# A change to a kernel

A Trainium2 kernel in raw Bass. Each change is traced through the code before it is run; then its result is given, and at the end why.

## The inputs

The reference program's inputs, by name, type and shape:

~~~text
x: float32 [6250, 64]
src: int32 [200000]
dst: int32 [200000]
edge_attr_32: float32 [200000, 32]
edge_type_4: int32 [200000]
L0_gnn_W: float32 [4, 64, 64]
L0_gnn_b: float32 [4, 64]
L0_gnn_w_ih: float32 [192, 64]
L0_gnn_w_hh: float32 [192, 64]
L0_gnn_b_ih: float32 [192]
L0_gnn_b_hh: float32 [192]
L1_gnn_W: float32 [64, 64]
L1_gnn_a: float32 [1, 128]
L3_gnn_u: float32 [16, 1]
L3_gnn_W1: float32 [97, 128]
L3_gnn_b1: float32 [128]
L3_gnn_W2: float32 [128, 64]
L3_gnn_b2: float32 [64]
~~~

## The kernel

This version passes the check below. Parts that the changes do not touch are left out, as marked.

~~~python
import concourse.bass as bass
from concourse import mybir
from contextlib import ExitStack
from itertools import count
from math import prod
F32 = mybir.dt.float32
BF16 = mybir.dt.bfloat16
F16 = mybir.dt.float16
I32 = mybir.dt.int32
ALU = mybir.AluOpType
ACT = mybir.ActivationFunctionType
AX = mybir.AxisListType
P = 128
N = 6250
NB = 49
NP = NB * P
D = 64
FA = 32
KT = 4
STEPS = 4
E = 200000
EC = 1568
# ... lines 23 to 28 left out
STR = 4
# ... lines 30 to 39 left out
BT = 8
NBT = EC // BT
MW = NB + P
SC = 16
SRT_W = FA + 1
CH = 7
SLAB = 49
NS = EC // SLAB
# ... lines 48 to 53 stand in the diff
        self.eng, self.sem, self.n, self.base = eng, sem, 0, 0
    def __call__(self, ins):
        self.n += 1
        ins.then_inc(self.sem, 1)
        self.eng.wait_ge(self.sem, self.base + self.n)
    def enter(self, i, per):
        self.base, self.n, self.per = self.base + self.n + i * per, 0, per
    def leave(self, base0, turns):
        assert self.n == self.per, (self.n, self.per)
        self.base, self.n = base0 + turns * self.per, 0
def build(nc, x, src, dst, attr, etype, W0, b0, wih, whh, bih, bhh, W1g, a1, u3, W13, b13, W23, b23, out):
# ... lines 65 to 76 left out
    def sems(st, *names):
        made_here = [nc.alloc_semaphore(n) for n in names]
        st.held += made_here
        return made_here
# ... lines 81 to 83 left out
    def sb(st, name, shape, dt=F32):
        return st.enter_context(nc.sbuf_tensor(f"{name}_{next(made)}", shape, dt))
    ps_all = top.enter_context(nc.psum_tensor("ps_all", [P, 8 * 512], F32))
    def bank(b, n=1):
        return ps_all[:, b * 512:(b + n) * 512]
# ... lines 89 to 94 left out
    def later(i, at):
        return not isinstance(i, int) or i >= at
    with top:
        rec_d = nc.dram_tensor("rec_d", (P * W + DUM, 1), I32).ap()
        cnt_d = [nc.dram_tensor(f"cnt{k}_d", (ROWS, 512), F16).ap() for k in range(2)]
        csum_d = nc.dram_tensor("csum_d", (NP, NP), F32).ap()
        xs_d = nc.dram_tensor("xs_d", (XN * P, P), F32).ap()
        srt_d = nc.dram_tensor("srt_d", (ET, SRT_W), F32).ap()
        keys_d = nc.dram_tensor("keys_d", (P, EC), F32).ap()
# ... lines 104 to 109 stand in the diff
        dot_d = nc.dram_tensor("dot_d", (NP,), F32).ap()
        dot3_d = nc.dram_tensor("dot3_d", (3, NP), BF16).ap()
        iota = sb(top, "iota", [P, P])
        ident = sb(top, "ident", [P, P])
        tri = sb(top, "tri", [P, P])
        ones = sb(top, "ones", [P, P])
# ... lines 116 to 118 left out
        with ExitStack() as rank:
            posI2 = sb(rank, "posI2", [P, EC], I32)
            srcF = sb(rank, "srcF", [P, EC])
            sF = sb(rank, "sF", [P, EC])
            dF = sb(rank, "dF", [P, EC])
            lF = sb(rank, "lF", [P, EC])
            payI = sb(rank, "payI", [P, EC], I32)
            trash = sb(rank, "trash", [P, EC])
            trash2 = sb(rank, "trash2", [P, EC])
            triB = sb(rank, "triB", [P, P])
            identb = sb(rank, "identb", [P, P], BF16)
            S = [sb(rank, f"S{h}", [P, BT, NB], BF16) for h in range(2)]
# ... lines 131 to 136 stand in the diff
                dve.tensor_tensor(M[h][:, :, 0:NB], across(iota[:, 0:NB], BT), along(dF[:, cols], NB), ALU.is_equal)
                return dve.tensor_tensor(M[h][:, :, NB:MW], across(iota[:, :], BT), along(lF[:, cols], P), ALU.is_equal)
            with Phase() as ph:
                (s_c, s_m, s_ld, s_df, s_def, s_v, s_z) = sems(
                    ph, *("a_" + n for n in ("const", "memset", "load", "defaults", "stored", "dve", "zeroed")))
                srcI = sb(ph, "srcI", [P, EC], I32)
# ... lines 143 to 152 left out
                def _(pool):
# ... lines 154 to 160 left out
                    pool.memset(ident[:, :], 0.0).then_inc(s_z, 1)
# ... lines 162 to 168 left out
                def _(sp):
                    sp.wait_ge(s_m, 3)
                    for tile, a in ((srcI, src), (dstI, dst), (etI, etype)):
                        sp.dma_start(tile[0:P - 1, :], a[0:(P - 1) * EC].rearrange("(p c) -> p c", c=EC)).then_inc(s_ld, 16)
                        sp.dma_start(tile[P - 1:P, 0:TAIL], a[(P - 1) * EC:E].rearrange("(p c) -> p c", p=1)).then_inc(s_ld, 16)
# ... lines 174 to 182 left out
                def _(dve):
# ... lines 184 to 197 left out
                    dve.tensor_copy(lF[:, :], t1[:, :])
                    link(dve.scalar_tensor_tensor(t2[:, :], etI[:, :], float(P), t2[:, :], ALU.mult, ALU.add))
                    dve.scalar_tensor_tensor(payI[:, :], t1[:, :], 512.0, t2[:, :], ALU.mult, ALU.add)
                    dve.scalar_tensor_tensor(trash[:, :], ioC[:, :], float(P * W), flag[:, :], ALU.add, ALU.mult)
                    link(dve.scalar_tensor_tensor(trash2[:, :], ioC[:, :], float(E), flag[:, :], ALU.add, ALU.mult))
            with Phase() as ph:
# ... lines 204 to 209 stand in the diff
                zero = sb(ph, "zero", [P, 256])
                OH = sb(ph, "OH", [NB, TW])
                win = sb(ph, "win", [P, 32])
                six = sb(ph, "six", [P, 1])
                cnt = sb(ph, "cnt", [NB, NB])
                cntI = sb(ph, "cntI", [NB, NB], I32)
# ... lines 216 to 220 left out
                st2 = sb(ph, "st2", [NB, P])
                G = sb(ph, "G", [NB, 100])
# ... lines 223 to 227 left out
                ioW = E1[0:NB, :, :].rearrange("s c k -> s (c k)")
                sd = sb(ph, "sd", [P, 32, 2])
                (wsel, nsel, val, jj, j15, sst, q1, same, main, last, xs, xi, f1, f2, blk) = (
                    sb(ph, n, [P, 32]) for n in ("wsel", "nsel", "val", "jj", "j15", "sst", "q1", "same", "main", "last",
                                                 "xs", "xi", "f1", "f2", "blk"))
                (i1, i2, destI) = (sb(ph, n, [P, 32], I32) for n in ("i1", "i2", "destI"))
# ... lines 234 to 239 stand in the diff
                @block.gpsimd
                def _(pool):
                    pool.iota(ioW, [[1, TW]], base=0, channel_multiplier=0,
                              allow_small_or_imprecise_dtypes=True).then_inc(s_c, 1)
                    pool.iota(win[:, :], [[1, 32]], base=0, channel_multiplier=32,
                              allow_small_or_imprecise_dtypes=True).then_inc(s_c, 1)
                    pool.iota(six[:, :], [[1, 1]], base=0, channel_multiplier=1,
# ... lines 247 to 252 stand in the diff
                    sp.wait_ge(s_wr, 32)
                @block.vector
                def _(dve):
                    link = Chain(dve, s_v)
                    link(dve.memset(zero[:, :], 0.0))
                    for h in range(2):
                        marks(dve, h, h * BT).then_inc(s_mk[h], 1)
                    with dve.Fori(1, NBT // 2) as i:
                        for h in range(2):
                            dve.wait_ge(s_us[h], i)
                            marks(dve, h, i * (2 * BT) + h * BT).then_inc(s_mk[h], 1)
                    dve.wait_ge(s_kp[0], NBT // 2)
                    dve.wait_ge(s_kp[1], NBT // 2)
# ... lines 266 to 277 left out
                    link(dve.tensor_tensor(st2[:, :], st2[:, :], h2[:, :], ALU.subtract))
                    dve.wait_ge(s_st, 1)
                    link(dve.tensor_copy(rst[:, 0:2], psH[0:NB, 200:202]))
                    link(dve.tensor_tensor(rst[:, 2:3], rst[:, 0:1], rs[:, 0:1], ALU.add))
                    dve.tensor_scalar(G[:, 0:NB], exs[:, :], rst[:, 0:1], None, ALU.add)
                    dve.tensor_copy(G[:, NB:2 * NB], nw[:, :])
# ... lines 284 to 291 stand in the diff
                    wv = GT[:, 0:32, 0:NB]
                    nv = GT[:, 0:32, NB:2 * NB]
                    dve.memset(le[:, :, NB:NB + 1], 0.0)
                    dve.wait_ge(s_gt, 1)
                    link(dve.tensor_tensor(le[:, :, 0:NB], wv, along(win[:, :], NB), ALU.is_le))
                    dve.tensor_reduce(f1[:, :], le[:, :, 0:NB], AX.X, ALU.add)
# ... lines 298 to 361 left out
                @block.tensor
                def _(pe):
                    def counted(i, h):
                        pe.wait_ge(s_mk[h], i + 1)
                        if later(i, 1):
                            pe.wait_ge(s_kp[h], i)
# ... lines 368 to 373 stand in the diff
                        for h in range(2):
                            counted(i, h)
                    pe.wait_ge(s_ps, 1)
                    pe.matmul(psH[0:NB, 200:202], tri[0:NB, 0:NB], rs[:, :], start=True, stop=True,
                              skip_group_check=True).then_inc(s_st, 1)
                    pe.wait_ge(s_G, 1)
# ... lines 380 to 386 left out
                    pe.matmul(psH[:, 204:205], tri[:, :], tot[:, :], start=True, stop=True,
                              skip_group_check=True).then_inc(s_xo, 1)
                    pe.wait_ge(s_gt, 1)
                    pe.transpose(bank(1)[:, 0:NB], st2[:, :], ident[0:NB, 0:NB])
                    pe.transpose(bank(1)[:, 64:64 + NB], h2[:, :], ident[0:NB, 0:NB])
                    pe.wait_ge(s_ex, 32)
                    for k in range(2):
                        for c in range(32):
                            mm = pe.matmul(psH[0:1, 208 + k * P:208 + (k + 1) * P], sd[:, c, k:k + 1], E1[:, c, :],
                                           start=c == 0, stop=c == 31, skip_group_check=True)
# ... lines 397 to 402 stand in the diff
                            act.sem_inc(s_tick, 1)
                            act.activation(hist[:, bass.ds(i * 2 + h, 1), :].rearrange("s a c -> s (a c)"), psC[h],
                                           ACT.Copy).then_inc(s_kp[h], 1)
                    act.wait_ge(s_bt, 1)
                    for b in range(7):
                        n = 2 if b == 6 else 5
                        cp = act.activation(GT[:, b * 5:b * 5 + n, :], psT[:, b, 0:n * 100].rearrange("p (c k) -> p c k", k=100),
                                            ACT.Copy)
                    cp.then_inc(s_gt, 1)
            with Phase() as ph:
# ... lines 413 to 428 stand in the diff
                ps2 = sb(ph, "ps2", [P, BT])
                S += [sb(ph, f"S{h}", [P, BT, NB], BF16) for h in (2, 3)]
# ... lines 431 to 445 stand in the diff
                    sp.wait_ge(s_pd, 16)
                def column(j):
                    at = (j % 2) * MW
# ... lines 449 to 503 stand in the diff
                        batch(0, b, False)
                    with pe.Fori(1, NBT // 4 - 1) as i:
                        for b in range(4):
                            batch(i, b, False)
                    for b in range(4):
# ... lines 509 to 546 stand in the diff
                        for j in range(half * 4, half * 4 + 4):
                            q = column(j)
                            to = pq[half][:, j % 4, :]
                            dve.scalar_tensor_tensor(to[:, 0:NB], q[:, 0:NB], 1.0, M[b][:, j, 0:NB], ALU.mult, ALU.mult,
                                                     accum_out=rr[h][:, j, 0:1])
                            last = dve.scalar_tensor_tensor(to[:, NB:MW], q[:, NB:MW], 1.0, M[b][:, j, NB:MW], ALU.mult,
                                                            ALU.mult, accum_out=rr[h][:, j, 1:2])
                        last.then_inc(s_prod, 1)
                    def placed(i, b):
# ... lines 556 to 558 left out
                        dve.wait_ge(s_prod, (i * 4 + b) * 2 + 2)
# ... lines 560 to 563 left out
                        link(dve.scalar_tensor_tensor(ps2[:, :], lo[:, :], float(W), trash[:, cols], ALU.mult, ALU.add))
                        if later(i, 1):
                            dve.wait_ge(s_sc[b], i * (16 * BT))
                        dve.tensor_tensor(posS[b][:, :], hi[:, :], ps2[:, :], ALU.add)
                        dve.tensor_copy(payS[b][:, :], payI[:, cols]).then_inc(s_pos[b], 1)
                    def batch(i, b, ahead, final):
# ... lines 570 to 577 stand in the diff
                            based(1 - h)
                            dve.wait_ge(s_G, i * 4 + b + 2)
                            earlier(1 - h)
# ... lines 581 to 588 stand in the diff
                        batch(0, b, True, False)
                    n0 = link.base + link.n
                    with dve.Fori(1, NBT // 4 - 1) as i:
                        link.enter(i - 1, 4 * PER)
                        for b in range(4):
                            batch(i, b, True, False)
# ... lines 595 to 598 left out
                def _(pool):
                    with pool.Fori(0, NBT // 4) as i:
                        for c in range(2):
                            pool.wait_ge(s_pos[2 * c], i + 1)
                            pool.wait_ge(s_pos[2 * c + 1], i + 1)
                            pool.sem_inc(s_tick, 1)
# ... lines 605 to 608 left out
                    for b in range(4):
                        pool.wait_ge(s_sc[b], 16 * BT * (NBT // 4))
        with Phase() as ph:
            s_sd = sems(ph, "d_marks0", "d_marks1")
            s_mk = sems(ph, *(f"d_keys{q}" for q in range(STR)))
            s_mm = sems(ph, *(f"d_counted{q}" for q in range(STR)))
            s_ev = sems(ph, *(f"d_kept{q}" for q in range(STR)))
            s_even = sems(ph, *(f"d_even{k}" for k in range(4 * STR)))
            s_odd = dma_sems(*(f"d_odd{k}" for k in range(4 * STR)))
            (s_tick, s_ld, s_v, s_c) = sems(ph, *("d_" + n for n in ("tick", "load", "dve", "const")))
# ... lines 619 to 637 left out
            def _(dve):
# ... lines 639 to 649 left out
                def marks(i, u, free):
                    h = u % 2
                    w = i * 4 + u
                    if free is not None:
                        for q in range(STR):
                            dve.wait_ge(s_mm[q], free)
                    dve.tensor_tensor(Sw[h][:, :, :], across(ioH[:, 0:P], STR),
                                      slV[:, :, bass.ds(w, 1)].broadcast_to((P, STR, P)), ALU.is_equal).then_inc(s_sd[h], 1)
                    dve.tensor_tensor(Dw[h][:, :, :], across(idH[:, :], STR),
                                      smV[:, :, bass.ds(w, 1)].broadcast_to((P, STR, P)), ALU.mult).then_inc(s_sd[h], 1)
                    for q in range(STR):
                        dve.tensor_scalar(Kw[q][h][:, :], ioH[:, :], kkT[:, bass.ds(i * 4 + (q * SW + u), 1)], None,
                                          ALU.is_equal).then_inc(s_mk[q], 1)
# ... lines 663 to 668 left out
            def _(act):
                def turn(i, u):
                    for q in range(STR):
# ... lines 672 to 675 left out
                        act.activation(R[q][u][:, :], ps[q][u % 2], ACT.Copy).then_inc(s_ev[q], 1)
# ... lines 677 to 682 left out
            def _(pe):
                pe.wait_ge(s_v, STR)
                def turn(i, u):
                    h = u % 2
                    pe.wait_ge(s_sd[h], i * 4 + (u // 2 * 2 + 2))
                    for q in range(STR):
                        pe.wait_ge(s_mk[q], i * 4 + (u + 1))
# ... lines 690 to 702 left out
            def stores(eng, kind, half, done):
                with eng.Fori(0, IT) as i:
# ... lines 705 to 709 left out
                    for u in range(4):
                        for q in range(STR):
                            eng.wait_ge(s_ev[q], i * 4 + (u + 1))
                            eng.dma_start(cnt_d[half][bass.ds(to[q][u], HP, step=QP), :],
                                          R[q][u][half:P:2, :]).then_inc(done[q * 4 + u], 16)
            @block.sync
            def _(sp):
                sp.dma_start(rec[:, :], rec_d[0:P * W, :].rearrange("(p w) a -> p (w a)", p=P)).then_inc(s_ld, 16)
                sp.dma_start(smF[:, :], same_d[0:W].rearrange("(a n) -> a n", a=1).broadcast_to((P, W))).then_inc(s_ld, 16)
# ... lines 719 to 754 left out
        class Scans:
            def __init__(self, st, lo, hi):
                self.lo, self.hi = lo, hi
                (self.s_us, self.s_pv) = sems(st, "k_used", "k_before")
                self.s_in = sems(st, "k_slab0", "k_slab1")
                self.s_wr = sems(st, "k_stored0", "k_stored1")
# ... lines 761 to 770 left out
            def pool_load(self, pool, i, k):
                pool.dma_start(self.slab[k][:, :, :], self.sv[:, bass.ds(i * SLAB, SLAB), :]).then_inc(self.s_in[k], 16)
# ... lines 773 to 796 left out
            def quarter(self, dve, link, i, per, n, k):
# ... lines 798 to 813 left out
                if k == 3:
                    link(sc)
                    link(dve.tensor_copy(state[:, :], res[:, SLAB - 1, :]))
                    dve.sem_inc(self.s_us, 1)
        class Sorted:
            def __init__(self, st, lo, hi, added):
# ... lines 820 to 822 left out
                self.s_own = sems(st, "q_rows0", "q_rows1")
                (self.s_st, self.s_tick) = sems(st, "q_cleared", "q_tick")
# ... lines 825 to 838 left out
            def more(self, pool, n):
                rows, cols = [nc.values_load_multi_w_load_instructions(
# ... lines 841 to 846 left out
            def pool(self, pool):
# ... lines 848 to 853 left out
                def group(i, k, full, follow):
                    pool.wait_ge(self.s_ft[k], got(i, full))
                    pool.sem_inc(self.s_tick, 1)
# ... lines 857 to 859 left out
                    pool.sem_inc(self.s_tick, 1)
# ... lines 861 to 893 left out
        with l0:
# ... lines 895 to 901 left out
            with Phase() as ph:
                (s_ld, s_v, s_var, s_dev, s_z, s_tp, s_f, s_tr, s_cp, s_p0, s_r1, s_p1, s_cst) = sems(
# ... lines 904 to 907 left out
                S = sb(ph, "S", [P, NB, 2 * D])
# ... lines 909 to 916 left out
                def _(pool):
# ... lines 918 to 920 left out
                    pool.memset(S[:, :, 0:D], 0.0).then_inc(s_z, 1)
# ... lines 922 to 957 left out
                def _(act):
                    norm_act(act, tiles, s_var, s_dev)
                    act.wait_ge(s_f, 1)
                    act.activation(H3[0][:, :, 0:D], feat, ACT.Copy).then_inc(s_p0, 1)
                    for i in range(NL):
                        act.wait_ge(s_tr, i + 1)
                        act.activation(AGH[:, i * LOT * P:(i + 1) * LOT * P].rearrange("p (k m) -> p k m", m=P),
                                       pst[i % 2][:, 0:LOT, :], ACT.Copy).then_inc(s_cp, 1)
                        if i == 2:
                            act.wait_ge(s_r1, 1)
                            act.activation(H3[0][:, :, D:2 * D], rest[:, :, :], ACT.Copy).then_inc(s_p1, 1)
                @block.vector
                def _(dve):
# ... lines 971 to 975 left out
                    dve.sem_inc(s_f, 1)
                    dve.wait_ge(s_tp, 1)
                    dve.tensor_copy(Wg[:, :].rearrange("p (k m) -> p k m", k=2), psw[:, 0:2, :])
                    for u in range(2):
                        rows = slice(u * D, (u + 1) * D)
# ... lines 981 to 984 left out
                    dve.sem_inc(s_r1, 1)
                    dve.wait_ge(s_p1, 1)
                    dve.tensor_tensor(H3[0][:, :, 2 * D:3 * D], rest[:, :, :], H3[0][:, :, D:2 * D], ALU.subtract)
            def gnn_step(st):
                first, final = st == 0, st == STEPS - 1
                lots = {0: (0, 17, None), 1: (17, 34, (0, 56)), 2: (34, 49, (56, XN))}.get(st)
                Hc, Hn = H3[st % 2], H3[(st + 1) % 2]
                with Phase() as ph:
                    t = f"f{st}_"
                    s_ld = sems(ph, *(t + f"load{b}" for b in range(4)))
                    s_us = sems(ph, *(t + f"used{b}" for b in range(4)))
                    (s_b, s_hx, s_xm, s_xa, s_xt, s_xd, s_ax, s_T, s_agg, s_gt, s_sig, s_tt, s_tan, s_h, s_tr, s_p0, s_r1,
                     s_p1, s_p2, s_hl, s_tick, s_v) = sems(ph, *(t + n for n in (
# ... lines 998 to 1012 left out
                    if first:
                        s_cs, s_bb, s_xs, s_bz = sems(ph, t + "summed", t + "bias", t + "xsummed", t + "cleared")
                        s_co = sems(ph, t + "sumout0", t + "sumout1")
                        s_xo = sems(ph, t + "xout0", t + "xout1")
                        s_bo = sems(ph, t + "biasout0", t + "biasout1")
# ... lines 1018 to 1025 left out
                    if st == 2:
                        (s_bd,) = sems(ph, t + "bounds")
# ... lines 1028 to 1041 left out
                    def _(sp):
                        if not first:
                            sp.dma_start(AGH[0:D, :], base_d).then_inc(s_b, 16)
                        def load(i, u, ch):
# ... lines 1046 to 1050 left out
                            sp.sem_inc(s_tick, 1)
                            for half in range(2):
                                if isinstance(i, int) and i * BODY + u == LASTG:
                                    sp.dma_start(C[b][half:P:2, :, 0, :],
                                                 cv5[half][:, LASTG, ch * CH:(ch + 1) * CH, 0, :]).then_inc(s_ld[b], 16)
# ... lines 1056 to 1059 left out
                        def summed(i, u, ch):
                            k = u * CH + ch
                            sp.wait_ge(s_cs, i * (BODY * CH) + (k + 1))
                            sp.sem_inc(s_tick, 1)
# ... lines 1064 to 1066 left out
                        def biased(i, u):
                            sp.wait_ge(s_bb, i * BODY + (u + 1))
                            sp.sem_inc(s_tick, 1)
                            w = P * (1 if isinstance(i, int) and i * BODY + u == LASTG else 2)
                            sp.dma_start(base_d[:, bass.ds((i * BODY + u) * 256, w)], bb[u % 2][:, 0:w]).then_inc(s_bo[u % 2], 16)
# ... lines 1072 to 1083 left out
                        def extra(e):
                            if e >= 4:
                                sp.wait_ge(s_xm, CH * (e - 3))
                                sp.sem_inc(s_tick, 1)
                            for half in range(2):
                                sp.dma_start(C[e % 4][half:P:2, :, :, :].rearrange("p s d n -> p (s d n)"),
                                             xv[half][:, e * 2 * CH * 512:(e + 1) * 2 * CH * 512]).then_inc(s_ld[e % 4], 16)
                        def extra_out(y):
                            sp.wait_ge(s_xs, y + 1)
                            sp.sem_inc(s_tick, 1)
# ... lines 1094 to 1118 left out
                    def _(pool):
                        for y in range(XN // 2):
# ... lines 1121 to 1125 left out
                            if y >= 2:
                                pool.wait_ge(s_xm, y - 1)
                                pool.sem_inc(s_tick, 1)
# ... lines 1129 to 1141 left out
                    def _(pe):
                        def counted(y):
# ... lines 1144 to 1198 left out
                        def msgs(i, u):
# ... lines 1200 to 1213 left out
                            mm.then_inc(s_T, 1)
# ... lines 1215 to 1225 left out
                        def turned(i, u):
                            g = i * BODY + u
                            pe.wait_ge(s_h, g + 1)
                            if later(g, 1):
                                pe.wait_ge(s_p2, g)
                            for d in range(pairs(g)):
                                mm = pe.transpose(psTr[:, d, :], GH[u % 2][:, d * P:(d + 1) * P], ident[:, :])
                            mm.then_inc(s_tr, 1)
# ... lines 1234 to 1253 left out
                    def _(act):
                        if first:
                            act.wait_ge(s_bz, 1)
                        for y in range(XN // 2):
# ... lines 1258 to 1264 left out
                            act.activation(AXs[k][:, :], acc[k], ACT.Copy).then_inc(s_xa, 1)
                        act.wait_ge(s_xt, XN // 2)
                        def post(i, u):
# ... lines 1268 to 1273 left out
                            if later(g, 2):
                                act.wait_ge(s_T, g - 1)
                            if first:
                                act.activation(CX[u % 2][0:nu * D, :], psC[u % 2][0:nu * D, :], ACT.Copy)
                            act.activation(AXs[u % 2][0:nu * D, :], acc[u % 2][0:nu * D, :], ACT.Copy).then_inc(s_ax, 1)
                            h = AGH[hi, bass.ds(g * 256, w)]
                            if later(g, 2):
                                act.wait_ge(s_tr, g - 1)
                                act.sem_inc(s_tick, 1)
                            act.activation(GH[u % 2][hi, 0:w], h, ACT.Copy).then_inc(s_hl, 1)
# ... lines 1284 to 1289 left out
                            if not final:
                                act.wait_ge(s_h, g + 1)
                                act.sem_inc(s_tick, 1)
# ... lines 1293 to 1295 left out
                                act.activation(Hn[:, blocks, 0:D], psTr[:, 0:nu, D:2 * D], ACT.Copy).then_inc(s_p0, 1)
                                act.wait_ge(s_r1, g + 1)
                                act.activation(Hn[:, blocks, D:2 * D], r1[:, 0:nu, :], ACT.Copy).then_inc(s_p1, 1)
# ... lines 1299 to 1305 left out
                    def _(dve):
                        link = Chain(dve, s_v)
                        def extra(y):
                            k, e, j = y % 2, y // CH, y % CH
                            if first:
# ... lines 1311 to 1317 left out
                                dve.sem_inc(s_xs, 1)
# ... lines 1319 to 1328 left out
                            dve.sem_inc(s_xd, 1)
                        if first:
# ... lines 1331 to 1333 left out
                            dve.sem_inc(s_bz, 1)
                        else:
                            dve.wait_ge(s_b, 16)
# ... lines 1337 to 1339 left out
                        def summed(i, u, ch):
# ... lines 1341 to 1350 left out
                            half = c2[:, :, 0:nu, :].rearrange("p s d n -> p (s d) n") if nu == 2 else c2[:, :, 0, :]
# ... lines 1352 to 1354 left out
                            dve.sem_inc(s_cs, 1)
                        def agg(i, u):
# ... lines 1357 to 1359 left out
                            dve.wait_ge(s_T, g + 1)
                            if first:
# ... lines 1362 to 1364 left out
                                dve.sem_inc(s_bb, 1)
# ... lines 1366 to 1384 left out
                        def rest(i, u):
# ... lines 1386 to 1393 left out
                            dve.tensor_tensor(r1[:, 0:nu, :], psTr[:, 0:nu, D:2 * D], Hn[:, blocks, 0:D],
                                              ALU.subtract).then_inc(s_r1, 1)
                            dve.wait_ge(s_p1, g + 1)
                            dve.tensor_tensor(Hn[:, blocks, 2 * D:3 * D], r1[:, 0:nu, :], Hn[:, blocks, D:2 * D],
                                              ALU.subtract).then_inc(s_p2, 1)
# ... lines 1399 to 1458 left out
        with ExitStack() as late:
            H = sb(late, "H", [P, NB, D])
            a_s = sb(late, "a_s", [P, 2, NB])
            with Phase() as ph:
                (s_tail, s_turn, s_rows, s_back, s_car) = sems(ph, *("l_" + n for n in ("tails", "turned3", "rows", "back", "carries")))
                (s_ld, s_z, s_v, s_var, s_dev, s_tp, s_w, s_in, s_t, s_c, s_h, s_hc, s_dt, s_row, s_cut, s_dot) = sems(
                    ph, *("l_" + n for n in ("load", "zero", "dve", "var", "dev", "turned", "weights", "staged", "turned2",
                                             "sbuf", "products", "copied", "dots", "dotrows", "dotparts", "dotsout")))
                S = sb(ph, "S", [P, NB, 2 * D])
# ... lines 1468 to 1487 left out
                def _(pool):
                    pool.memset(raw[:, :], 0.0).then_inc(s_z, 1)
                    pool.memset(S[:, :, 0:D], 0.0).then_inc(s_z, 1)
# ... lines 1491 to 1503 left out
                def _(pe):
                    pe.wait_ge(s_tail, 1)
                    pe.transpose(pc[0:2 * FA, 0:P], state[:, :], ident[:, :])
                    pe.transpose(pc[0:2 * FA, P:2 * P], contE[:, :], ident[:, :]).then_inc(s_turn, 1)
# ... lines 1508 to 1512 left out
                    for i in range(NL):
# ... lines 1514 to 1524 left out
                        if i == 1:
                            pe.wait_ge(s_rows, 1)
                            pe.transpose(pc[:, 2 * P:2 * P + 2 * FA], carryR[:, 0:P],
                                         ident[0:2 * FA, 0:2 * FA]).then_inc(s_back, 1)
                    pe.wait_ge(s_dt, 1)
                    pe.transpose(psw[0:NB, 0:P], a_s[:, 1, :], ident[:, :]).then_inc(s_row, 1)
                @block.scalar
                def _(act):
                    norm_act(act, tiles, s_var, s_dev)
                    for i in range(NL):
# ... lines 1535 to 1537 left out
                        act.activation(stT[:, i % 2, :, :], pst[i % 2][:, 0:LOT, :], ACT.Copy).then_inc(s_c, 1)
                @block.vector
                def _(dve):
                    link = Chain(dve, s_v)
                    dve.tensor_copy(contE[:, :], whole[:, 0:1].broadcast_to((P, 2 * FA))).then_inc(s_tail, 1)
                    norm_dve(dve, link, S[:, :, D:2 * D], tiles, s_var, s_dev)
                    dve.sem_inc(s_in, 1)
# ... lines 1545 to 1557 left out
                    dve.sem_inc(s_rows, 1)
# ... lines 1559 to 1569 left out
                    dve.sem_inc(s_dt, 1)
# ... lines 1571 to 1577 left out
                    dve.sem_inc(s_cut, 1)
# ... lines 1579 to 1610 left out
            with Phase() as ph:
                s_ld = sems(ph, *(f"n_load{k}" for k in range(4)))
                (s_rd, s_one, s_clr, s_v, s_b, s_r, s_u, s_e, s_pr, s_hd, s_mm, s_m, s_x, s_o, s_tn, s_on) = sems(
# ... lines 1614 to 1640 left out
                def _(sp):
                    sp.dma_start(ad[:, :], dot_d.rearrange("(a n) -> a n", a=1).broadcast_to((P, NP))).then_inc(s_rd, 16)
                    for g in range(3):
                        at, to = piece(5 * g).start, piece(min(5 * g + 4, NU - 1)).stop
                        sp.dma_start(ad3[32 * g:32 * g + 3, 0:to - at], dot3_d[:, at:to]).then_inc(s_rd, 16)
# ... lines 1646 to 1650 left out
                def _(dve):
# ... lines 1652 to 1656 left out
                    dve.wait_ge(s_rd, 64)
# ... lines 1658 to 1661 left out
                    def largest(s):
# ... lines 1663 to 1670 left out
                        dve.scalar_tensor_tensor(bias[s % 2][:, :], a_s[:, 0, s:s + 1], 0.2, lk[:, :], ALU.mult,
                                                 ALU.add).then_inc(s_b, 1)
# ... lines 1673 to 1695 left out
                def _(act):
                    def positive(n):
                        s, k = divmod(n, NU)
                        if k == 0:
                            act.wait_ge(s_b, s + 1)
# ... lines 1701 to 1704 left out
                        act.activation(room[k % 2], ad[:, piece(k)], ACT.Relu, bias=as8[:, s:s + 1],
                                       scale=0.8).then_inc(s_r, 1)
# ... lines 1707 to 1722 left out
                def _(pe):
# ... lines 1724 to 1727 left out
                    for s in range(NB + 1):
                        for k in range(NU):
                            if s < NB:
                                pe.wait_ge(s_r, s * NU + k + 1)
                                rows, cols = parts3(k)
                                pe.matmul(room[k % 2], ones3[rows, :], ad3[rows, cols], start=False, stop=True,
                                          skip_group_check=True).then_inc(s_u, 1)
# ... lines 1735 to 1745 left out
            with Phase() as ph:
# ... lines 1747 to 1847 left out
                def _(pe):
                    def perceptron(j):
                        n, part = divmod(j, 3)
# ... lines 1851 to 1901 left out
~~~

## The check

Each version is built for the chip and then run in the instruction-level simulator with its race detector on. The run must end, and the outputs must be finite and agree with the reference within bounds. A version can fail by a data race, a semaphore race, a deadlock, NaN or inf, wrong values, a read of memory that it has not written, or a refusal by the build. The simulator fills memory that was never written with NaN and refuses most reads of bytes that still belong to an earlier tile.

## Change 1, to the kernel above

~~~diff
--- before.py
+++ after.py
@@ -48,6 +48,8 @@
 LOT = 7
 NL = NB // LOT
 HALF = 25 * P
+RB = (EC + P - 1) // P
+KB = D + NB
 assert W >= NB * NB + ET // P and SW % 4 == 0 and NBT % 4 == 0 and EC % SC == 0 and TAIL % SC == 0
 class Chain:
     def __init__(self, eng, sem):
@@ -104,6 +106,7 @@
         pos_d = nc.dram_tensor("pos_d", (P, EC), I32).ap()
         seg_d = nc.dram_tensor("seg_d", (ET, 2 * FA), F32).ap()
         car_d = nc.dram_tensor("car_d", (P, 2 * FA), F32).ap()
+        row_d = nc.dram_tensor("row_d", (RB * P * P,), BF16).ap()
         same_d = nc.dram_tensor("same_d", (TW,), F32).ap()
         dest_d = nc.dram_tensor("dest_d", (TW,), I32).ap()
         base_d = nc.dram_tensor("base_d", (D, NP), F32).ap()
@@ -131,6 +134,7 @@
             M = [sb(rank, f"M{h}", [P, BT, MW], BF16) for h in range(2)]
             base = sb(rank, "base", [NB, MW], I32)
             hist = sb(rank, "hist", [NB, NBT, MW], F16)
+            lane, times, less = (sb(rank, n, [KB, 1]) for n in ("lane", "times", "less"))
             def marks(dve, h, at):
                 cols = bass.ds(at, BT)
                 dve.tensor_tensor(S[h][:, :, :], across(iota[:, 0:NB], BT), along(sF[:, cols], NB), ALU.is_equal)
@@ -204,6 +208,7 @@
                 s_mk = sems(ph, "b_marks0", "b_marks1")
                 s_us = sems(ph, "b_used0", "b_used1")
                 s_kp = sems(ph, "b_kept0", "b_kept1")
+                (s_rt, s_rc, s_rd) = sems(ph, *("b_" + n for n in ("rowsturned", "rowscopied", "rowsout")))
                 (s_tick, s_v, s_ps, s_st, s_G, s_oh, s_bt, s_gt, s_tt, s_xo, s_ex, s_xe, s_tab, s_wr, s_c) = sems(
                     ph, *("b_" + n for n in ("tick", "dve", "sums", "starts", "rows", "reached", "looked", "looksb",
                                              "totals", "offsets", "extras", "extrasps", "tables", "stored", "const")))
@@ -234,6 +239,8 @@
                 tot = sb(ph, "tot", [P, 1])
                 psH = bank(0)
                 psC = [bank(1 + h)[0:NB, 0:MW] for h in range(2)]
+                rowS = sb(ph, "rowS", [P, RB, P], BF16)
+                isHi = sb(ph, "isHi", [KB, 1])
                 total = sb(ph, "total", [NB, MW])
                 psT = bank(1, 7).rearrange("p (b n) -> p b n", b=7)
                 block = ph.enter_context(nc.Block())
@@ -247,6 +254,9 @@
                               allow_small_or_imprecise_dtypes=True).then_inc(s_c, 1)
                 @block.sync
                 def _(sp):
+                    sp.wait_ge(s_rc, 4)
+                    sp.dma_start(row_d.rearrange("(b c p) -> c b p", c=P, p=P), rowS[:, :, :]).then_inc(s_rd, 16)
+                    sp.wait_ge(s_rd, 16)
                     sp.wait_ge(s_tab, 1)
                     sp.dma_start(same_d.rearrange("(p c) -> p c", p=P), same[:, :]).then_inc(s_wr, 16)
                     sp.dma_start(dest_d.rearrange("(p c) -> p c", p=P), destI[:, :]).then_inc(s_wr, 16)
@@ -284,8 +294,12 @@
                     dve.tensor_copy(G[:, 98:99], six[0:NB, :])
                     dve.memset(G[:, 99:100], 1.0)
                     link(dve.tensor_scalar(st2[:, :], st2[:, :], rst[:, 1:2], None, ALU.add))
-                    dve.tensor_scalar(base[:, 0:NB], G[:, 0:NB], float(P), None, ALU.mult)
-                    dve.tensor_copy(base[:, NB:MW], st2[:, :]).then_inc(s_G, 1)
+                    dve.tensor_scalar(base[:, 0:NB], G[:, 0:NB], float(P), 1024.0, ALU.mult, ALU.add)
+                    dve.tensor_scalar(base[:, NB:MW], st2[:, :], 1024.0, None, ALU.add).then_inc(s_G, 1)
+                    link(dve.tensor_scalar(isHi[:, :], six[0:KB, :], float(D), None, ALU.is_ge))
+                    dve.scalar_tensor_tensor(lane[:, :], isHi[:, :], -float(D), six[0:KB, :], ALU.mult, ALU.add)
+                    dve.tensor_scalar(times[:, :], isHi[:, :], 2047.0, 1.0, ALU.mult, ALU.add)
+                    dve.tensor_scalar(less[:, :], isHi[:, :], -1024.0, 1024.0, ALU.mult, ALU.add)
                     link(dve.tensor_scalar(OH[:, :], ioW, rst[:, 0:1], None, ALU.is_ge))
                     dve.scalar_tensor_tensor(OH[:, :], ioW, rst[:, 2:3], OH[:, :], ALU.is_lt,
                                              ALU.mult).then_inc(s_oh, 1)
@@ -368,6 +382,11 @@
                         for j in range(BT):
                             mm = pe.matmul(psC[h], S[h][:, j, :], M[h][:, j, :], start=j == 0, stop=j == BT - 1)
                         mm.then_inc(s_us[h], 1)
+                    for b in range(RB):
+                        n = min(P, EC - b * P)
+                        mm = pe.transpose(bank(3 + b // 4)[0:n, b % 4 * P:(b % 4 + 1) * P], sF[:, b * P:b * P + n], ident[:, :])
+                        if b % 4 == 3 or b == RB - 1:
+                            mm.then_inc(s_rt, 1)
                     for h in range(2):
                         counted(0, h)
                     with pe.Fori(1, NBT // 2) as i:
@@ -397,6 +416,12 @@
                     mm.then_inc(s_xe, 1)
                 @block.scalar
                 def _(act):
+                    for k in range(4):
+                        act.wait_ge(s_rt, k + 1)
+                        n = 4 if k < 3 else 1
+                        m = P if k < 3 else EC - 12 * P
+                        act.activation(rowS[0:m, k * 4:k * 4 + n, :],
+                                       bank(3 + k)[0:m, 0:n * P].rearrange("p (b e) -> p b e", e=P), ACT.Copy).then_inc(s_rc, 1)
                     with act.Fori(0, NBT // 2) as i:
                         for h in range(2):
                             act.wait_ge(s_us[h], i + 1)
@@ -413,16 +438,16 @@
                 s_mk = sems(ph, *(f"c_marks{k}" for k in range(4)))
                 s_pos = sems(ph, *(f"c_placed{k}" for k in range(4)))
                 s_sc = dma_sems(*(f"c_scattered{k}" for k in range(4)))
-                (s_tick, s_v, s_b, s_T, s_sT, s_G, s_Gm, s_pre, s_hist, s_Q, s_prod) = sems(
-                    ph, *("c_" + n for n in ("tick", "dve", "base", "turned", "turnsb", "equal", "earlier", "counts",
-                                             "counted", "looked", "read")))
-                sT = [sb(ph, f"sT{h}", [NB, BT, P], BF16) for h in range(2)]
-                sK = [sb(ph, f"sK{h}", [NB, BT, P], BF16) for h in range(2)]
+                s_rk = sems(ph, *(f"c_rows{k}" for k in range(4)))
+                (s_tick, s_v, s_b, s_sT, s_G, s_Gm, s_pa, s_pb, s_ha, s_hb, s_Q, s_prod) = sems(
+                    ph, *("c_" + n for n in ("tick", "dve", "base", "turned", "equal", "earlier", "counts0", "counts1",
+                                             "counted0", "counted1", "looked", "read")))
+                rk = [sb(ph, f"rk{k}", [KB, BT * P], BF16) for k in range(4)]
+                sT = [sb(ph, f"sT{k}", [KB, BT, P], BF16) for k in range(4)]
                 Gm = [sb(ph, f"Gm{h}", [P, BT, P], BF16) for h in range(2)]
-                part = [sb(ph, f"part{k}", [NB, MW], I32) for k in range(2)]
-                lo16 = [sb(ph, f"lo16{h}", [NB, MW], F16) for h in range(2)]
-                hi16 = [sb(ph, f"hi16{h}", [NB, MW], F16) for h in range(2)]
-                pre = [sb(ph, f"pre{h}", [NB, MW], F16) for h in range(2)]
+                part = sb(ph, "part", [KB, MW], I32)
+                lohi = [sb(ph, f"lohi{h}", [KB, MW], F16) for h in range(2)]
+                pre = [None] + [sb(ph, f"pre{j}", [KB, MW], F16) for j in range(1, BT)]
                 pq = [sb(ph, f"pq{h}", [P, 4, MW]) for h in range(2)]
                 rr = [sb(ph, f"rr{h}", [P, BT, 2]) for h in range(2)]
                 (lo, hi, rI) = (sb(ph, n, [P, BT], I32) for n in ("lo", "hi", "rI"))
@@ -431,15 +456,25 @@
                 M += [sb(ph, f"M{h}", [P, BT, MW], BF16) for h in (2, 3)]
                 posS = [sb(ph, f"posS{k}", [P, BT], I32) for k in range(4)]
                 payS = [sb(ph, f"payS{k}", [P, BT], I32) for k in range(4)]
-                psT = bank(0).bitcast(BF16).rearrange("p (k e) -> p k e", e=P)
                 psG = bank(1, 2).rearrange("p (k e) -> p k e", e=P)
                 psQ = [bank(3 + 2 * h, 2).rearrange("p (b n) -> p b n", b=2) for h in range(2)]
-                psH = bank(7)[0:NB, 0:MW]
+                psH = [bank(b)[0:KB, 0:MW] for b in (7, 0)]
                 (s_kd, s_pd) = dma_sems("c_keys", "c_ranks")
                 block = ph.enter_context(nc.Block())
                 @block.sync
                 def _(sp):
                     sp.dma_start(keys_d, srcF[:, :]).then_inc(s_kd, 16)
+                    def rows(u, b):
+                        sp.dma_start(rk[b][:, :].rearrange("p (a e) -> p a e", a=1),
+                                     row_d.rearrange("(a u e) -> a u e", a=1, e=BT * P)[:, bass.ds(u, 1), :].broadcast_to(
+                                         (KB, 1, BT * P))).then_inc(s_rk[b], 16)
+                    for b in range(4):
+                        rows(b, b)
+                    with sp.Fori(1, NBT // 4) as i:
+                        for b in range(4):
+                            sp.wait_ge(s_sT, i * 4 + (b - 3))
+                            sp.sem_inc(s_tick, 1)
+                            rows(i * 4 + b, b)
                     sp.wait_ge(s_pos[3], NBT // 4)
                     sp.dma_start(pos_d, posI2[:, :]).then_inc(s_pd, 16)
                     sp.wait_ge(s_kd, 16)
@@ -449,55 +484,62 @@
                     return psQ[j // 4][:, (j % 4) // 2, at:at + MW]
                 @block.tensor
                 def _(pe):
-                    def turned(m):
+                    def equal(b):
                         for j in range(BT):
-                            mm = pe.transpose(psT[0:NB, j, :], S[m][:, j, :], identb[:, :])
-                        mm.then_inc(s_T, 1)
-                    def equal(h):
-                        for j in range(BT):
-                            mm = pe.matmul(psG[:, j, :], sT[h][:, j, :], sT[h][:, j, :], start=True, stop=True)
+                            mm = pe.matmul(psG[:, j, :], sT[b][0:NB, j, :], sT[b][0:NB, j, :], start=True, stop=True)
                         mm.then_inc(s_G, 1)
-                    def looked(i, b, h, half):
-                        n = i * 4 + b
-                        if half == 0:
-                            pe.wait_ge(s_b, n + 1)
-                            if later(i, 1) or b:
-                                pe.wait_ge(s_pre, n * (BT - 1))
-                            pe.sem_inc(s_tick, 1)
-                            pe.matmul(psH, identb[0:NB, 0:NB], lo16[h][:, :], start=True, stop=True)
-                        for j in range(half * 4, half * 4 + 4):
-                            before = lo16[h] if j == 0 else pre[j % 2]
-                            if j:
-                                pe.wait_ge(s_pre, n * (BT - 1) + j)
-                            if j < BT - 1:
-                                pe.matmul(psH, S[b][:, j, :], M[b][:, j, :], start=False, stop=True,
-                                          skip_group_check=True).then_inc(s_hist, 1)
-                            pe.matmul(column(j), sT[h][:, j, :], before[:, :], start=True, stop=False, skip_group_check=True)
-                            pe.matmul(column(j), sK[h][:, j, :], hi16[h][:, :], start=False, stop=False,
-                                      skip_group_check=True)
-                            mm = pe.matmul(column(j), Gm[h][:, j, :], M[b][:, j, :], start=False, stop=True,
-                                           skip_group_check=True)
-                        mm.then_inc(s_Q, 1)
+                    def based(k, h):
+                        pe.matmul(psH[k], identb[0:KB, 0:KB], lohi[h][:, :], start=True, stop=True)
+                    def tallied(k, b, j):
+                        return pe.matmul(psH[k][0:NB, :], S[b][:, j, :], M[b][:, j, :], start=False, stop=True,
+                                         skip_group_check=True)
+                    def looked(b, h, j):
+                        pe.matmul(column(j), sT[b][:, j, :], (pre[j] if j else lohi[h])[:, :], start=True, stop=False,
+                                  skip_group_check=True)
+                        return pe.matmul(column(j), Gm[h][:, j, :], M[b][:, j, :], start=False, stop=True,
+                                         skip_group_check=True)
                     def batch(i, b, final):
                         n = i * 4 + b
                         h = b % 2
-                        if not final:
-                            pe.wait_ge(s_mk[(b + 1) % 4], i + (b + 1) // 4 + 1)
-                            pe.wait_ge(s_sT, n + 1)
-                            pe.sem_inc(s_tick, 1)
-                            turned((b + 1) % 4)
+                        pe.wait_ge(s_mk[b], i + 1)
+                        pe.wait_ge(s_b, n + 1)
+                        if later(i, 1) or b:
+                            pe.wait_ge(s_pa, n * 3)
+                            pe.wait_ge(s_pb, n * 4)
+                        pe.sem_inc(s_tick, 1)
+                        based(0, h)
+                        tallied(0, b, 0).then_inc(s_ha, 1)
+                        based(1, h)
+                        for j in range(4):
+                            mm = tallied(1, b, j)
+                        mm.then_inc(s_hb, 1)
                         pe.wait_ge(s_Gm, n + 1)
                         if later(i, 1) or b:
                             pe.wait_ge(s_prod, n * 2 - 1)
-                        looked(i, b, h, 0)
+                        looked(b, h, 0)
+                        pe.wait_ge(s_pa, n * 3 + 1)
+                        tallied(0, b, 1).then_inc(s_ha, 1)
+                        looked(b, h, 1)
+                        pe.wait_ge(s_pb, n * 4 + 1)
+                        tallied(1, b, 4).then_inc(s_hb, 1)
+                        pe.wait_ge(s_pa, n * 3 + 2)
+                        tallied(0, b, 2).then_inc(s_ha, 1)
+                        looked(b, h, 2)
+                        pe.wait_ge(s_pb, n * 4 + 2)
+                        tallied(1, b, 5).then_inc(s_hb, 1)
+                        pe.wait_ge(s_pa, n * 3 + 3)
+                        looked(b, h, 3).then_inc(s_Q, 1)
+                        pe.wait_ge(s_pb, n * 4 + 3)
+                        tallied(1, b, 6).then_inc(s_hb, 1)
                         if not final:
                             pe.wait_ge(s_sT, n + 2)
-                            equal(1 - h)
+                            equal((b + 1) % 4)
                         if later(i, 1) or b:
                             pe.wait_ge(s_prod, n * 2)
-                        looked(i, b, h, 1)
-                    pe.wait_ge(s_mk[0], 1)
-                    turned(0)
+                        for j in range(4, 7):
+                            looked(b, h, j)
+                        pe.wait_ge(s_pb, n * 4 + 4)
+                        looked(b, h, 7).then_inc(s_Q, 1)
                     pe.wait_ge(s_sT, 1)
                     equal(0)
                     for b in range(4):
@@ -509,38 +551,35 @@
                         batch(NBT // 4 - 1, b, b == 3)
                 @block.scalar
                 def _(act):
-                    def copied(h):
-                        act.activation(sT[h][:, :, :], psT[0:NB, :, :], ACT.Copy)
-                        act.activation(sK[h][:, :, :], psT[0:NB, :, :], ACT.Copy, scale=1024.0).then_inc(s_sT, 1)
-                    def batch(i, b, final):
-                        h = b % 2
+                    def batch(i, b):
                         n = i * 4 + b
-                        for j in range(1, BT):
-                            act.wait_ge(s_hist, n * (BT - 1) + j)
-                            act.activation(pre[j % 2][:, :], psH, ACT.Copy).then_inc(s_pre, 1)
-                            if j == 2 and not final:
-                                act.wait_ge(s_T, n + 2)
-                                copied(1 - h)
-                    act.wait_ge(s_T, 1)
-                    copied(0)
+                        for k, j in ((0, 1), (1, 4), (0, 2), (1, 5), (0, 3), (1, 6), (1, 7)):
+                            if k == 0:
+                                act.wait_ge(s_ha, n * 3 + j)
+                            else:
+                                act.wait_ge(s_hb, n * 4 + (j - 3))
+                            act.activation(pre[j][:, :], psH[k], ACT.Copy).then_inc((s_pa, s_pb)[k], 1)
                     for b in range(4):
-                        batch(0, b, False)
-                    with act.Fori(1, NBT // 4 - 1) as i:
+                        batch(0, b)
+                    with act.Fori(1, NBT // 4) as i:
                         for b in range(4):
-                            batch(i, b, False)
-                    for b in range(4):
-                        batch(NBT // 4 - 1, b, b == 3)
+                            batch(i, b)
                 @block.vector
                 def _(dve):
                     link = Chain(dve, s_v)
+                    link(dve.memset(part[:, :], 0))
                     PER = 2 + 3
+                    def marked(i, b):
+                        marks(dve, b, i * (4 * BT) + b * BT).then_inc(s_mk[b], 1)
+                        dve.wait_ge(s_rk[b], i * 16 + 16)
+                        dve.tensor_scalar(sT[b][:, :, :].rearrange("p k e -> p (k e)"), rk[b][:, :], lane[:, 0:1], times[:, 0:1],
+                                          ALU.is_equal, ALU.mult).then_inc(s_sT, 1)
                     def earlier(h):
                         dve.tensor_tensor(Gm[h][:, :, :], psG[:, :, :], across(tri[:, :], BT), ALU.mult).then_inc(s_Gm, 1)
                     def based(h):
-                        dve.tensor_scalar(part[0][:, :], base[:, :], 1023, None, ALU.bitwise_and)
-                        link(dve.tensor_scalar(part[1][:, :], base[:, :], 10, None, ALU.arith_shift_right))
-                        dve.tensor_copy(lo16[h][:, :], part[0][:, :])
-                        dve.tensor_copy(hi16[h][:, :], part[1][:, :]).then_inc(s_b, 1)
+                        dve.tensor_scalar(part[0:NB, :], base[:, :], 2047, None, ALU.bitwise_and)
+                        link(dve.tensor_scalar(part[D:KB, :], base[:, :], 11, None, ALU.arith_shift_right))
+                        dve.tensor_scalar(lohi[h][:, :], part[:, :], less[:, 0:1], None, ALU.subtract).then_inc(s_b, 1)
                     def read(i, b, half):
                         h = b % 2
                         dve.wait_ge(s_Q, (i * 4 + b) * 2 + half + 1)
@@ -570,8 +609,7 @@
                         h = b % 2
                         read(i, b, 0)
                         if ahead:
-                            m = (b + 2) % 4
-                            marks(dve, m, i * (4 * BT) + (b + 2) * BT).then_inc(s_mk[m], 1)
+                            marked(i + (b + 2) // 4, (b + 2) % 4)
                         if not final:
                             unit = hist[:, bass.ds(i * 4 + b, 1), :].rearrange("s a c -> s (a c)")
                             link(dve.tensor_tensor(base[:, :], base[:, :], unit, ALU.add))
@@ -581,8 +619,8 @@
                         read(i, b, 1)
                         placed(i, b)
                     based(0)
-                    for h in range(2):
-                        marks(dve, h, h * BT).then_inc(s_mk[h], 1)
+                    for b in range(2):
+                        marked(0, b)
                     dve.wait_ge(s_G, 1)
                     earlier(0)
                     for b in range(4):
~~~

### Trace

1. Hunks in order.
- Constants: `RB` = 13, `KB` = 113.
- New DRAM `row_d`, 13·128·128 bf16.
- New `lane`, `times`, `less` [113, 1].
- Phase b semaphores `s_rt`, `s_rc`, `s_rd`; tiles `rowS` [128, 13, 128] bf16, `isHi`.
- SP: stores `rowS` into `row_d`.
- DVE: `base` gains 1024; fills `isHi`, `lane`, `times`, `less`.
- PE: 13 transposes of `sF` into banks 3 to 6.
- ACT: four copies of those banks into `rowS`.
- Phase c: `s_rk`, `s_pa`, `s_pb`, `s_ha`, `s_hb`; tiles `rk`, `sT` (four, 113 rows), `part`, `lohi`, `pre[1..7]`; `psT`, `sK` go; `psH` becomes banks 7 and 0.
- SP: broadcast loads of `row_d` into `rk[b]`.
- PE, ACT, DVE `batch` rewritten; `marked` and `based` on DVE.

2. Transposes. `n = min(P, EC - b * P)`: b = 0..11 give 128; b = 12 gives 1568 − 1536 = 32. Block 12 lands in `bank(6)[0:32, 0:128]`. `s_rt` rises at b = 3, 7, 11, 12, four in all; matmuls complete in program order, as the Trainium skill page "TensorE: Matmul & The Clock Gate" states, so each increment covers its bank. Each output fits a bank, fp32 in and out. `sF` and `ident` come from phase a. Do banks 3 to 6 clash with `psT = bank(1, 7)`? PE writes them only after `pe.wait_ge(s_G, 1)`, which follows DVE's waits on `s_kp`, raised by later ACT instructions than the four copies. The banks are free by then.

3. ACT copies. k = 0, 1, 2: `n = 4`, `m = P`, writing `rowS[0:128, 0:12, :]`. k = 3: `n = 1`, `m = EC - 12 * P` = 32, writing `rowS[0:32, 12:13, :]`. Each waits on `s_rt` ≥ k + 1 and reads only what PE wrote. Written under the name `rowS`: blocks 0..11 whole, and 32 partitions of block 12.

4. The store. `sp.wait_ge(s_rc, 4)` orders it after all copies. The source is `rowS[:, :, :]`, all 128 partitions and all 13 blocks. Who writes `rowS[32:128, 12, :]`? `rowS` is allocated by this diff and appears in three places: the allocation, the ACT copy, the DMA. The left-out lines belong to the passing version, which has no such name. The only memsets printed in the phase are on `zero`, `G` and `le`. So 96 partitions × 256 bytes are read by the DMA with no write under this tensor. The space either was never written or held a tile of phase a (`srcI` and its neighbours were allocated at the same point of the stack and freed). A DMA's read of such bytes, never written or an earlier tile's, is refused by the simulator. This holds on every schedule, as soon as `s_rc` reaches 4.

5. If those bytes were merely NaN-filled and the DMA went through: they land at `row_d` elements from (12·128 + 32)·128 = 200704 on. Phase c loads rows u = 0..195 of 1024 elements, ending at 196·1024 = 200704. The tail is never loaded, so no NaN would reach compute. The fault is the read itself, not its value.

6. DVE constants. `six` is an iota over partitions; its shown arguments are base 0, multiplier 1. `isHi` = partition ≥ 64, linked before use. `lane` = p or p − 64, `times` = 1 or 2048, `less` = 1024 or 0. `six` is already read two lines above. They live in the `rank` stack and cross the phase barrier. Rows 49..63 have `lane` 49..63, which no source block equals provided `sF` is below 49; the line that writes `sF` is left out.

7. DVE `based`. `part` is zeroed and linked. `part[0:NB]` = base & 2047, `part[64:113]` = base >> 11, an output start at partition 64 with 49 partitions from an input at partition 0; the Trainium skill does not say this is refused for a single-input instruction. `link` on the second instruction precedes the subtraction. Values: low = (base' & 2047) − 1024 in [−1024, 1023]; high·2048 + low = base' − 1024, the old base. Adding at most 7·128 = 896 keeps low under 1920, exact in fp16. Rows 49..63 hold −1024 and meet zeros in `sT`. The arithmetic closes.

8. `rk` loads. Prologue u = 0..3. Trip i, slot b waits `s_sT` ≥ 4i + b − 3: i = 1, b = 0 gives 1, the `marked` of batch 0, which read `rk[0]`. i = 48, b = 3 gives 192, the `marked` of batch 191, then loads u = 195. DVE waits `s_rk[b]` ≥ 16i + 16, one DMA per slot in flight because the next load needs that `marked`. `row_d` is complete through `sp.wait_ge(s_rd, 16)` in phase b. Row u, element k·128 + e is `sF[e, 8u + k]`, as needed.

9. `sT[b]` and `S[b]` reuse. `marked` for batch n + 2 comes after `read(i, b, 0)`, which waits `s_Q` ≥ 2n + 1. The slot's previous user is batch n − 2, whose PE reads precede that increment. Closed by `dve.wait_ge(s_Q, ...)`.

10. PE against ACT. Per batch `s_ha` rises 3 (tallies 0, 1, 2) and `s_hb` 4 (group 0..3, then 4, 5, 6). ACT waits 3n + j and 4n + j − 3 and raises `s_pa` 3, `s_pb` 4. Each further tally into bank 7 waits `s_pa` 3n + 1, 3n + 2; into bank 0 `s_pb` 4n + 1..3; the next `based` waits 3n and 4n. No PE write overlaps an ACT read of a bank. `looked(j)` for j = 1, 2, 3 follows `s_pa` 3n + j; j = 4..6 follow `s_pb` 4n + 3; j = 7 waits 4n + 4. Overwriting `pre[j]` in batch n + 1 needs `s_ha` or `s_hb` from a PE instruction after all batch n reads. For n = 195: 588 and 784, matching ACT's totals.

11. Accumulation bits. `based(k, h)` has `start=True` over partitions 0..112, setting bits on columns 0..176 of four quadrants; tallies with `start=False` add on 0..48. The Trainium skill page "PSUM — Partial Sum Buffer" warns that two open groups in one bank clash; columns j and j + 1 share a bank, but each `looked` finishes its two matmuls before the next starts.

12. Removed waits: `s_T` and `s_sT ≥ n + 1` guarded `psT`, now gone. `lohi[h]` for batch n + 1 is rewritten after `s_Q` ≥ 2n + 1, past batch n − 1's reads. `psG` rewrite follows `s_Gm` ≥ n + 1. `equal` waits `s_sT` ≥ n + 2, raised in DVE batch n − 1, which of PE's work needs only PE batch n − 1: no cycle. SBUF total cannot be formed; phase c grows by roughly 11 KiB per partition.

13. Weighing. Phase c's counts, orders and arithmetic close. The one certain fault is the early phase b store of `rowS[:, :, :]`, reading `rowS[32:128, 12, :]` that nothing wrote under that name. A build refusal over space or the partition shift in step 7 remains possible and would come earlier, but no printed line shows it. The forecast is a refused read of unwritten or stale SBUF.

Verdict before the run: it reads memory that it has not written, or goes out of bounds (chance of passing: 17 in 100).

### Result

The version read memory that it had not written, or went out of bounds.

~~~text
RuntimeError: Attempt to read data for sbuf tensor rowS_73 (id: 79) accessed memory that's partially uninitialized
~~~

## Trying a fix

Step 4 found it: the uninitialized part of `rowS_73` is `rowS[32:128, 12, :]`, read by SP's store. A repair must send only what ACT wrote; splitting the store suffices, because step 5 shows the remaining part of `row_d` is never loaded. Clearing `rowS` would need another wait.

~~~diff
--- before.py
+++ after.py
@@ -256,6 +256,9 @@
                 def _(sp):
                     sp.wait_ge(s_rc, 4)
-                    sp.dma_start(row_d.rearrange("(b c p) -> c b p", c=P, p=P), rowS[:, :, :]).then_inc(s_rd, 16)
-                    sp.wait_ge(s_rd, 16)
+                    rowV = row_d.rearrange("(b c p) -> c b p", c=P, p=P)
+                    tail = EC - (RB - 1) * P
+                    sp.dma_start(rowV[:, 0:RB - 1, :], rowS[:, 0:RB - 1, :]).then_inc(s_rd, 16)
+                    sp.dma_start(rowV[0:tail, RB - 1:RB, :], rowS[0:tail, RB - 1:RB, :]).then_inc(s_rd, 16)
+                    sp.wait_ge(s_rd, 32)
                     sp.wait_ge(s_tab, 1)
                     sp.dma_start(same_d.rearrange("(p c) -> p c", p=P), same[:, :]).then_inc(s_wr, 16)
~~~

The two stores read blocks 0 to 11 whole and 32 partitions of block 12, exactly the ACT copies' output. They write `row_d` up to element 200704, where the last load ends. Each adds 16, so the wait becomes 32; no space is added. The stores are disjoint. The main risk is a second fault in the rewritten phase c, which the first run never reached; its printed waits and arithmetic close, so passing is likely. Chance of passing: 80 in 100.

The patched version passed the check.

The run confirms that the unwritten read was the only fault the check finds; nothing was run on a chip. The patch cures it: the two stores name just the written region, and the wait of 32 counts both, with no order beyond that. The change is kept whole, and what it gives up is one DMA becoming two. No other printed line reads `rowS` this way. Sending only what ACT wrote was one repair and not the only one: clearing the rest of the last block would also do, if the clear is ordered before the store, and a raised count in the wait on `s_rc` could give that order without another wait.

## Why change 1 failed

The check refuses a DMA like this store, whose SBUF source covers bytes not written under that tensor, whatever later becomes of the values. Before the change these lines had no staging tile and no such store: PE transposed whole `S[m]` tiles, so no block was short. By the code, only the checker objects: the stale bytes would land in the tail of `row_d`, which no load reaches. A chip run was not made.

The trace in hindsight. Step 4 decided it, by setting the DMA's source against the region that step 3 counted. Three details of the trace are false, and none touches the verdict. Step 6 says `six` is read two lines above; `dve.tensor_copy(G[:, 98:99], six[0:NB, :])` stands five lines above the `isHi` line. Step 12 puts the growth of phase c at roughly 11 KiB per partition; by the printed shapes it is 8546 bytes, about 8.3 KiB: `rk` adds 8192, the four `sT` take what `sT` and `sK` took, `pre` adds 1770, and `part` and `lohi` save 708 each. Step 11 says that columns j and j + 1 share a bank; by `column(j)`, whose bank index is `(j % 4) // 2` within `psQ[j // 4]`, that holds for even j only. Step 4 left open whether the bytes were never written or belonged to a phase a tile, a guess at the allocator; the message says partially uninitialized. Step 6 rested on left-out lines for the range of `sF`, and step 7 assumed the range of `base`. The patched version touches only the store and passes, so the space doubt and the `part[D:KB, :]` partition shift of steps 7 and 13 draw no build refusal, and the phase c counts hold in the simulator. The trace named no second fault, and the run showed none.

To carry over. When a new staging tile is filled block by block and the last block is short, compare the partitions and blocks that have been written under that tensor, by whatever instruction, with the slice that a later instruction or DMA reads; a full `[:, :, :]` source includes the unwritten tail even when the destination's tail is unused.
